# A change to a kernel

A Trainium2 kernel in raw Bass. Each change is traced through the code before it is run; then its result is given, and at the end why.

## The inputs

From the reference program:

~~~python
kernel_name = 'mk_conv_seq_d1_conv_nhwc768_1b4fcf'
_drawn_inputs = setup_inputs
def setup_inputs(seed: int = 0):
    np.random.seed(seed)
    _w = jnp.asarray
    def _rec_inputs():
        import jax
        import jax.numpy as jnp
        _gk = jax.random.key(seed)
        x = -4.65e-05 + 0.9999 * jax.random.normal(jax.random.fold_in(_gk, 1), (4, 128, 128, 768), jnp.float32)
        return x
    x = _rec_inputs()
    def _L0_conv_setup():
        import jax, jax.numpy as jnp
        import numpy as np
        HIDDEN = 768
        NUM_BLOCKS = 8
        BLOCK = HIDDEN // NUM_BLOCKS
        FACTOR = 1
        LAMBDA = 0.01
        SCALE = 0.02
        def _softshrink(v, lam):
            return jnp.sign(v) * jnp.maximum(jnp.abs(v) - lam, 0.0)
        key = jax.random.key(seed)
        k0, k1, k2, k3, k4 = jax.random.split(key, 5)
        B, H, W, C = (4, 128, 128, HIDDEN)
        x = jax.random.normal(k0, (B, H, W, C), dtype=jnp.float32)
        w1 = SCALE * jax.random.normal(k1, (2, NUM_BLOCKS, BLOCK, BLOCK * FACTOR), dtype=jnp.float32)
        b1 = SCALE * jax.random.normal(k2, (2, NUM_BLOCKS, BLOCK * FACTOR), dtype=jnp.float32)
        w2 = SCALE * jax.random.normal(k3, (2, NUM_BLOCKS, BLOCK * FACTOR, BLOCK), dtype=jnp.float32)
        b2 = SCALE * jax.random.normal(k4, (2, NUM_BLOCKS, BLOCK), dtype=jnp.float32)
        return {'x': x, 'w1': w1, 'b1': b1, 'w2': w2, 'b2': b2}
    _L0_conv_all = _L0_conv_setup()
    _L0_conv_in = {k: v for k, v in _L0_conv_all.items() if k in ('w1', 'b1', 'w2', 'b2', )}
    del _L0_conv_all
    return {
        "x": x,
        "L0_conv_w1": _L0_conv_in["w1"],
        "L0_conv_b1": _L0_conv_in["b1"],
        "L0_conv_w2": _L0_conv_in["w2"],
        "L0_conv_b2": _L0_conv_in["b2"],
    }
def setup_inputs(seed=0):
    import zlib
    import numpy as np
    out = dict(_drawn_inputs(seed))
    spreads = {}
    factors = {'L0_conv_b1': 8.0}
    for name, (base, spread) in spreads.items():
        noise = np.random.default_rng([zlib.crc32(name.encode()), seed]).standard_normal(out[name].shape)
        drawn = base * np.exp(spread * noise) if base else spread * noise
        out[name] = jnp.asarray(drawn.astype(out[name].dtype))
    for name, factor in factors.items():
        out[name] = (out[name] * factor).astype(out[name].dtype)
    return out
~~~

## The kernel

This version passes the check below. Parts that the changes do not touch are left out, as marked.

~~~python
from contextlib import ExitStack
import numpy as np
import concourse.bass as bass
from concourse import mybir
F32 = mybir.dt.float32
F32R = mybir.dt.float32r
ALU = mybir.AluOpType
ACT = mybir.ActivationFunctionType
IMAGES, SIZE, HIDDEN, BLOCKS = 4, 128, 768, 8
BLOCK = HIDDEN // BLOCKS
UNITS = IMAGES * BLOCKS
HALF = SIZE // 2
LAMBDA = 0.01
FW_EVEN, FW_ODD, FH, IH, IH_FIRST, FLIP_RE, FLIP_IM, IW_COS, IW_SIN = (slice(SIZE * i, SIZE * (i + 1)) for i in range(9))
GROUPS = [(1, 2, 3, 4), (0, None, HALF, None)] + [tuple(range(k, k + 4)) for k in range(5, HALF - 3, 4)]
GROUPS += [(HALF - 3, HALF - 2, HALF - 1, None)]
NS = len(GROUPS)
REAL = 1
PITCH = SIZE + 4
TILE_ROWS = 3 * SIZE // 4
MIDDLE = TILE_ROWS // 2
THIRD = BLOCK // 3
SPREAD = SIZE // 4
A_ROWS = 4
NA = TILE_ROWS // A_ROWS
CHUNK = 4
NQ = BLOCK // CHUNK
RING = 4
BATCH = 2
F_SLOTS = [(0, HALF + 1), (HALF + 1, SIZE)]
PIECES = [(1, 11), (12, 23), (24, 35), (36, 47)]
NP = len(PIECES)
FOLD_ROWS = 6
NFOLD = 2 * NP
A_ORDER = [g for t in range(NP) for b in range(3) for g in ((t, b), (2 * NP - 1 - t, b))]
def group_rows(t, b):
    if t < NP:
        return [12 * t + 3 * i + b for i in range(A_ROWS)]
    return [j if j < TILE_ROWS else MIDDLE for j in (12 * t + 3 * i + 3 - b for i in range(A_ROWS))]
# ... lines 40 to 45 left out
def image_row(j):
    return 4 * (j // 3) + (0, 1, 3)[j % 3]
# ... lines 48 to 55 left out
def sum_rows(b):
    own = [image_row(j) for j in range(TILE_ROWS)]
    spread = [4 * i + 2 for i in range(SPREAD)]
    last = spread[SPREAD // 2:]
    if b == 0:
        last = last[-1:] + last[:-1]
    return spread[:SPREAD // 2] + own + last
EARLY = 18
INNER = (48, 81)
SEGMENTS = [(0, 0, BLOCK, 0, 0), (0, BLOCK, SIZE, 1, 0), (1, 0, HALF, 1, SIZE - BLOCK), (1, HALF, SIZE, 0, 0),
            (2, 0, BLOCK - HALF, 0, HALF), (2, BLOCK - HALF, SIZE, 1, 0)]
W2_COLUMNS = [tile * 2 * BLOCK for tile, *_ in SEGMENTS]
NEGATED = [(BLOCK, SIZE, 0), (0, HALF, 2 * BLOCK), (BLOCK - HALF, HALF, 4 * BLOCK), (HALF, SIZE, 4 * BLOCK)]
# ... lines 69 to 91 left out
    parts = [even * scale, odd * scale, fh[slot_rows()], ih[:, sum_rows(1)], ih[:, sum_rows(0)], (np.eye(SIZE) + flip) / 2, (np.eye(SIZE) - flip) / 2,
             iw_cos * scale, iw_sin * scale]
    return np.concatenate(parts, axis=1).astype(np.float32)
def fourier_mlp(nc, x, w1, b1, w2, b2, dft, out):
    with ExitStack() as ctx:
        def sb(name, shape, dtype=F32):
            return ctx.enter_context(nc.sbuf_tensor(name, shape, dtype))
        def sem(name):
            return ctx.enter_context(nc.semaphore(name))
        xs = [sb(f"x{i}", [SIZE, TILE_ROWS, SIZE]) for i in range(2)]
        spectrum = sb("spectrum", [SIZE, SIZE * PITCH])
        U = spectrum[:, :].rearrange("p (s j) -> p s j", j=PITCH)
        whole = [sb(f"whole{i}", [SIZE, 2, SIZE, 2]) for i in range(2)]
# ... lines 105 to 110 left out
        sums_high, sums_low = (sb(f"sums_{x}", [SIZE, RING, SIZE, CHUNK], F32R) for x in ("high", "low"))
# ... lines 112 to 120 left out
        LOW_ROW = 32
# ... lines 122 to 126 left out
        psum = ctx.enter_context(nc.psum_tensor("psum", [SIZE, 8, 512], F32))
        def bank(i, p=SIZE, n=512):
            return psum[0:p, i, 0:n]
        E_BANKS, F_BANKS = 3, [0, 1, 7]
        AHEAD = 2
        def bank_a(at):
            return bank(2 + at if at < AHEAD else 4 + at % 4)
        def banks_b(s):
            return 6 if s == 1 else 0
        def bank_b(s, k):
            return bank(banks_b(s) + k // 2)[:, (k % 2) * 2 * BLOCK:(k % 2 + 1) * 2 * BLOCK]
        def both_b(s):
            return psum[:, banks_b(s):banks_b(s) + 2, 0:4 * BLOCK].rearrange("p y (i o) -> p i y o", i=2)
# ... lines 140 to 144 left out
        def rows_d(s):
            return 8 if None not in GROUPS[s] else 6
        def parts_d(s):
            return bank_d(s).rearrange("p q c -> p c q")[:, :, 0:rows_d(s)]
        bank_flip = bank(0, SIZE, 2 * BLOCK).rearrange("p (k c) -> p k c", k=2)
        def bank_e(q):
            return bank(4 + q % E_BANKS).rearrange("p (c h) -> p h c", h=SIZE)
        def bank_f(q):
            return bank(F_BANKS[q % len(F_BANKS)] if q < NQ - 1 else 0).rearrange("p (h c) -> p h c", c=CHUNK)
        def spread_sums(q):
            first = bank_f(q)[:, 0]
            return bass.AP(first.tensor, first.offset, [first.ap[0], [(SIZE - SPREAD // 2) * CHUNK, 2], [CHUNK, SPREAD // 2], [1, CHUNK]])
        def spread_part(t, q):
            b, c = divmod(q * CHUNK, THIRD)
            second = (MIDDLE, MIDDLE + 2, MIDDLE + 1)[b]
            first = t[:, b, BLOCK + c:BLOCK + c + CHUNK]
            return bass.AP(first.tensor, first.offset, [first.ap[0], [(second - b) * SIZE, 2], [3 * SIZE, SPREAD // 2], [1, CHUNK]])
        x_loaded = [[sem(f"x_loaded{i}_{p}") for p in range(NP)] for i in range(2)]
        half_set, x_halved = sem("half_set"), sem("x_halved")
# ... lines 164 to 166 left out
        W_LOADS = 7 + 3 * len(SEGMENTS) + 3
        W_SIGNS = 2 + len(NEGATED)
# ... lines 169 to 172 left out
        middle_done = sem("middle_done")
        u_zeroed = sem("u_zeroed")
        early_gathered, first_halved = sem("early_gathered"), sem("first_halved")
        whole_gathered, halved_gathered = sem("whole_gathered"), sem("halved_gathered")
        a_done, evens_copied, odds_copied = sem("a_done"), sem("evens_copied"), sem("odds_copied")
        b_done, b_copied = sem("b_done"), sem("b_copied")
        c_done, relu_done = sem("c_done"), sem("relu_done")
        d_done, excess_done, shrunk = sem("d_done"), sem("excess_done"), sem("shrunk")
        b2_split, seeded = sem("b2_split"), sem("seeded")
        flip_done, flip_copied = sem("flip_done"), sem("flip_copied")
        e_done, high_copied, low_copied = sem("e_done"), sem("high_copied"), sem("low_copied")
        f_done, f_added = sem("f_done"), sem("f_added")
        pool_steps, dve_sums = sem("pool_steps"), sem("dve_sums")
        unfold_even, unfolded = sem("unfold_even"), sem("unfolded")
        block = ctx.enter_context(nc.Block())
        PAIRS = UNITS // 2
        UNROLL = 2
        PER_IMAGE = BLOCKS // 2
        def channels(m, par):
            return bass.ds((m % PER_IMAGE) * (2 * BLOCK) + par * BLOCK, BLOCK)
        def pixels(t, m, par):
            return t[m // PER_IMAGE].rearrange("h w c -> w h c")[:, :, channels(m, par)]
        def mirrored(t, lo, hi):
            return t[:, TILE_ROWS - hi:TILE_ROWS - lo + 1, :][:, ::-1, :]
# ... lines 197 to 213 left out
        TRANSFERS = [14] + [12] * (NP - 1)
        def columns(s):
            return [k for k, kw in enumerate(GROUPS[s]) if kw is not None]
        def first_parts(lo, hi):
            j = 2 + 2 * GROUPS[0][0]
            return U[:, lo:hi, j:j + 8].rearrange("p s (y c r) -> p c y s r", y=2, c=2)
        def pairs(s):
            return 1 if GROUPS[s][1] is None else 2
        def evict_views(g):
            (t, b), (own, spread) = g, group_slots(*g)
            j = 2 if t < NP else 4
            third = U[b * THIRD:(b + 1) * THIRD, spread:spread + A_ROWS, j:j + SIZE]
            if g == (2 * NP - 1, 0):
                return U[0:BLOCK, own:own + A_ROWS - 1, j:j + SIZE], U[0:BLOCK, HALF:HALF + 1, 2:SIZE + 2], third
            return U[0:BLOCK, own:own + A_ROWS, j:j + SIZE], third
        @block.sync
        def _(sp):
# ... lines 231 to 233 left out
            def load_w(m, par):
                blk = (m % PER_IMAGE) * 2 + par
                def put(dst, src):
                    sp.dma_start(dst, src).then_inc(w_loaded[par], 16)
                put(w1_whole[par][0:BLOCK], w1[:, blk].rearrange("r i o -> i r o"))
                for t, lo, rows in ((w1_whole, BLOCK, slice(HALF, BLOCK)), (w1_halved, 0, slice(0, HALF)),
# ... lines 240 to 277 left out
            for par in range(2):
                for p in range(NP):
                    sp.wait_ge(x_stored[par][p], PAIRS * (16 * TRANSFERS[p]))
        @block.gpsimd
        def _(pool):
            def fold(m, par):
                t = xs[par]
                steps = (m * 2 + par - 1) * (2 * NFOLD)
                for i in range(NFOLD):
                    lo, hi = max(i * FOLD_ROWS, 1), i * FOLD_ROWS + (FOLD_ROWS - 1)
                    if i % 2 == 0:
                        pool.wait_ge(x_loaded[par][i // 2], (m + 1) * (16 * TRANSFERS[i // 2]))
                    up, down, twice = t[:, lo:hi + 1, :], mirrored(t, lo, hi), doubled[:, 0:hi + 1 - lo]
                    if i > 0:
                        pool.wait_ge(x_folded[par], m * NFOLD + i)
                    else:
                        ends, odd, twice_odd = t[:, 0:MIDDLE + 1:MIDDLE, 0:BLOCK], t[:, MIDDLE, BLOCK:], doubled[:, FOLD_ROWS - 1, BLOCK:]
                        pool.tensor_tensor(ends, ends, ends, ALU.add)
                        pool.tensor_tensor(twice_odd, odd, odd, ALU.add)
                        pool.tensor_tensor(t[:, 0, BLOCK:], t[:, 0, BLOCK:], odd, ALU.add)
                    pool.tensor_tensor(twice, down, down, ALU.add).then_inc(pool_steps, 1)
                    pool.tensor_tensor(up, up, down, ALU.add).then_inc(pool_steps, 1)
                    pool.wait_ge(pool_steps, steps + 2 * (i + 1))
                    if i == 0:
                        pool.tensor_tensor(odd, t[:, 0, BLOCK:], twice_odd, ALU.subtract)
                    pool.tensor_tensor(down, up, twice, ALU.subtract).then_inc(x_folded[par], 1)
            def halve(n, par):
                part = xs[par][:, :, BLOCK:]
                pool.wait_ge(a_done, n * NA + NA)
                pool.tensor_tensor(part, part, half[:, :].unsqueeze(2).broadcast_to([SIZE, TILE_ROWS, THIRD]),
                                   ALU.mult).then_inc(x_halved, 1)
            pool.memset(half[:, :], 0.5).then_inc(half_set, 1)
            pool.wait_ge(half_set, 1)
            halve(0, 0)
            fold(0, 1)
            with pool.Fori(1, PAIRS) as m:
                for par in range(2):
                    pool.wait_ge(x_folded[1 - par], (m + par) * NFOLD)
                    halve(m * 2 + par - 1, 1 - par)
                    fold(m, par)
            halve(UNITS - 1, 1)
        @block.scalar
        def _(act):
            def gather(s):
                w, h, first = whole[s % 2], halved[s % 2], GROUPS[s][0]
                if s == REAL:
                    re, im = (U[:, :, j:j + 2].rearrange("p s k -> p k s") for j in (2, SIZE + 2))
                    act.activation(w[0:BLOCK, :, :, 0], re[0:BLOCK], ACT.Copy)
                    act.activation(w[BLOCK:SIZE, :, :, 0], im[HALF:BLOCK], ACT.Copy).then_inc(whole_gathered, 1)
                    act.activation(h[0:HALF, :, 0], im[0:HALF, 0], ACT.Copy)
                    act.activation(h[HALF:SIZE, :, 0], im[0:HALF, 1], ACT.Copy).then_inc(halved_gathered, 1)
                    return
                j = 2 + 2 * first
                if s == 0:
                    parts = first_parts(*INNER)
                    act.activation(w[0:BLOCK, :, slice(*INNER)], parts[0:BLOCK, 0], ACT.Copy)
                    act.activation(w[BLOCK:SIZE, :, slice(*INNER)], parts[HALF:BLOCK, 1], ACT.Copy).then_inc(whole_gathered, 1)
                    return
                if GROUPS[s][3] is None:
                    act.activation(w[0:BLOCK, 0], U[0:BLOCK, :, j:j + 2], ACT.Copy)
                    act.activation(w[BLOCK:SIZE, 0], U[HALF:BLOCK, :, j + 2:j + 4], ACT.Copy)
                    act.activation(w[0:BLOCK, 1, :, 0], U[0:BLOCK, :, j + 4], ACT.Copy)
                    act.activation(w[BLOCK:SIZE, 1, :, 0], U[HALF:BLOCK, :, j + 5], ACT.Copy).then_inc(whole_gathered, 1)
                    act.activation(h[0:HALF], U[0:HALF, :, j + 2:j + 4], ACT.Copy)
                    act.activation(h[HALF:SIZE, :, 0], U[0:HALF, :, j + 5], ACT.Copy).then_inc(halved_gathered, 1)
                    return
                parts = U[:, :, j:j + 8].rearrange("p s (y c r) -> p c y s r", y=2, c=2)
                act.activation(w[0:BLOCK], parts[0:BLOCK, 0], ACT.Copy)
                act.activation(w[BLOCK:SIZE], parts[HALF:BLOCK, 1], ACT.Copy).then_inc(whole_gathered, 1)
                act.activation(h[0:HALF], parts[0:HALF, 1, 0], ACT.Copy)
                act.activation(h[HALF:SIZE], parts[0:HALF, 1, 1], ACT.Copy).then_inc(halved_gathered, 1)
            def forward(n):
                for at in range(0, NA, 2):
                    act.wait_ge(a_done, n * NA + (at + 1))
                    src = bank_a(at).rearrange("p (s j) -> p s j", s=A_ROWS)
                    rows, third = evict_views(A_ORDER[at])
                    act.activation(rows, src[0:BLOCK], ACT.Copy)
                    act.activation(third, src[BLOCK:], ACT.Copy).then_inc(evens_copied, 1)
            def layers(m, par, n):
                act.wait_ge(u_zeroed, n + 2)
                act.wait_ge(evens_copied, n * (NA // 2) + NA // 2)
                act.wait_ge(odds_copied, n * (NA // 2) + NA // 2)
                gather(0)
                act.wait_ge(w_loaded[par], (m + 1) * W_LOADS * 16)
                for s in range(NS + 2):
                    if s + 1 < NS:
                        if s >= 1:
                            act.wait_ge(b_done, n * NS + s)
                        gather(s + 1)
                    for stage in ("sums", "tiles") if s < NS else ("tiles", "sums"):
                        if stage == "sums" and s >= 2:
                            t = s - 2
                            act.wait_ge(d_done, n * NS + (t + 1))
                            if t >= 1:
                                act.wait_ge(shrunk, n * NS + t)
                            act.activation(excess[:, :, 0:rows_d(t)], parts_d(t), ACT.Relu,
                                           bias=over[:, 0:1]).then_inc(excess_done, 1)
                        if stage == "tiles" and 1 <= s <= NS:
                            t = s - 1
                            act.wait_ge(c_done, n * NS + (t + 1))
                            tiles = hidden[t % 2]
                            act.activation(tiles[:, 0, 0:pairs(t)], bank_c[:, 0, 0:pairs(t)], ACT.Relu,
                                           bias=b1t[par][:, 0:1]).then_inc(relu_done, 1)
                            k = pairs(t) if None not in GROUPS[t] else 1
                            act.activation(tiles[:, 1, 0:k], bank_c[:, 1, 0:k], ACT.Relu,
                                           bias=b1t[par][:, 2:3]).then_inc(relu_done, 1)
                act.wait_ge(flip_done, n + 1)
                act.activation(U[:, 0:BLOCK, SIZE + 2:].rearrange("p c k -> p k c"), bank_flip,
                               ACT.Copy).then_inc(flip_copied, 1)
            def inverse(n):
                for q in range(NQ):
                    act.wait_ge(e_done, n * NQ + (q + 1))
                    act.activation(sums_high[:, q % RING], bank_e(q), ACT.Copy).then_inc(high_copied, 1)
            with act.Fori(0, PAIRS // UNROLL) as loop:
                for unit in range(2 * UNROLL):
                    m, par = loop * UNROLL + unit // 2, unit % 2
                    n = m * 2 + par
                    forward(n)
                    layers(m, par, n)
                    inverse(n)
        @block.vector
        def _(dve):
            dve.memset(over[:, :], -LAMBDA).then_inc(padding_set, 1)
# ... lines 401 to 408 left out
            dve.wait_ge(iw_split, 1)
            dve.tensor_tensor(iw_low[:, :, :], iw, iw_high[:, :, :], ALU.subtract).then_inc(iw_split, 1)
            t = xs[0]
            for i, (lo, hi) in enumerate(PIECES):
                up, down = t[:, lo:hi + 1, :], mirrored(t, lo, hi)
                dve.wait_ge(x_loaded[0][i], 16 * TRANSFERS[i])
                if i == 0:
                    ends, odd = t[:, 0:MIDDLE + 1:MIDDLE, 0:BLOCK], t[:, MIDDLE, BLOCK:]
                    dve.tensor_tensor(ends, ends, ends, ALU.add)
                    dve.tensor_tensor(t[:, 0, BLOCK:], t[:, 0, BLOCK:], odd, ALU.add)
                dve.tensor_tensor(up, up, down, ALU.add).then_inc(dve_sums, 1)
                dve.wait_ge(dve_sums, i + 1)
                if i == 0:
                    dve.scalar_tensor_tensor(odd, odd, -2.0, t[:, 0, BLOCK:], op0=ALU.mult, op1=ALU.add)
                dve.scalar_tensor_tensor(down, down, -2.0, up, op0=ALU.mult, op1=ALU.add).then_inc(x_folded[0], 2)
            dve.memset(U[0:BLOCK, HALF + 1:SIZE, 2:4], 0.0).then_inc(u_zeroed, 1)
            def unfold_step(n, par, k):
                x_unit, (lo, hi) = xs[par], PIECES[k // 2]
                up, down = x_unit[:, lo:hi + 1, :], mirrored(x_unit, lo, hi)
                if k == 0:
                    dve.wait_ge(f_added, n * NQ + NQ)
                even, odd = x_unit[:, 0, BLOCK:], x_unit[:, MIDDLE, BLOCK:]
                if k % 2 == 0:
                    if k == 0:
                        dve.tensor_tensor(even, even, odd, ALU.add)
                    dve.tensor_tensor(up, up, down, ALU.add).then_inc(unfold_even, 1)
                else:
                    dve.wait_ge(unfold_even, n * NP + (k // 2 + 1))
                    if k == 1:
                        dve.scalar_tensor_tensor(odd, odd, -2.0, even, op0=ALU.mult, op1=ALU.add)
                    dve.scalar_tensor_tensor(down, down, -2.0, up, op0=ALU.mult, op1=ALU.add).then_inc(unfolded, 1)
            def prepare_step(m, par, k):
                n = m * 2 + par
                if k == 0:
                    dve.wait_ge(w_loaded[par], (m + 1) * W_LOADS * 16)
                if k < 2:
                    part = (w1_whole[par][BLOCK:SIZE, 0], w1_halved[par][:, 0])[k]
                    dve.tensor_scalar(part, part, -1.0, None, ALU.mult).then_inc(w_negated, 1)
                elif k < W_SIGNS:
                    lo, hi, col = NEGATED[k - 2]
                    part = w2t[par][lo:hi, col:col + BLOCK]
                    dve.tensor_scalar(part, part, -1.0, None, ALU.mult).then_inc(w_negated, 1)
                elif k == W_SIGNS:
                    dve.tensor_copy(b2_parts[0:1, :], b2t[par][0:1, :]).then_inc(b2_split, 1)
                elif k == W_SIGNS + 1:
                    dve.tensor_copy(b2_high[LOW_ROW:, :], b2t[par][LOW_ROW:, :]).then_inc(b2_split, 1)
                else:
                    dve.wait_ge(b2_split, n * 3 + 2)
                    dve.tensor_tensor(b2_parts[LOW_ROW:LOW_ROW + 1, :], b2t[par][LOW_ROW:, :], b2_high[LOW_ROW:, :],
                                      ALU.subtract).then_inc(b2_split, 1)
            PREPARE = W_SIGNS + 3
            def forward(n):
                dve.memset(U[0:BLOCK, 0:HALF + 1, SIZE + 2:SIZE + 4], 0.0).then_inc(u_zeroed, 1)
                for at in range(1, NA, 2):
                    dve.wait_ge(a_done, n * NA + (at + 1))
                    src = bank_a(at).rearrange("p (s j) -> p s j", s=A_ROWS)
                    views = evict_views(A_ORDER[at])
                    if len(views) == 3:
                        dve.tensor_copy(views[0], src[0:BLOCK, 0:A_ROWS - 1])
                        dve.tensor_copy(views[1], src[0:BLOCK, A_ROWS - 1:])
                    else:
                        dve.tensor_copy(views[0], src[0:BLOCK])
                    dve.tensor_copy(views[-1], src[BLOCK:]).then_inc(odds_copied, 1)
                    if at in (EARLY - 1, EARLY + 1):
                        dve.wait_ge(evens_copied, n * (NA // 2) + EARLY // 2)
                        dve.wait_ge(odds_copied, n * (NA // 2) + EARLY // 2)
                        lo, hi = (0, INNER[0]) if at < EARLY else (INNER[1], SIZE)
                        parts = first_parts(lo, hi)
                        dve.tensor_copy(whole[0][0:BLOCK, :, lo:hi], parts[0:BLOCK, 0])
                        dve.tensor_copy(whole[0][BLOCK:SIZE, :, lo:hi], parts[HALF:BLOCK, 1]).then_inc(early_gathered, 1)
                        for y in range(2):
                            dve.tensor_copy(halved[0][y * HALF:(y + 1) * HALF, lo:hi], parts[0:HALF, 1, y])
                dve.wait_ge(evens_copied, n * (NA // 2) + NA // 2)
                dve.wait_ge(odds_copied, n * (NA // 2) + NA // 2)
                parts = first_parts(*INNER)
                dve.tensor_copy(halved[0][0:HALF, slice(*INNER)], parts[0:HALF, 1, 0])
                dve.tensor_copy(halved[0][HALF:SIZE, slice(*INNER)], parts[0:HALF, 1, 1]).then_inc(first_halved, 1)
            def layers(m, par, n, first, last):
                for s in range(NS + 2):
                    if s < NS:
                        k = pairs(s)
                        dve.wait_ge(b_done, n * NS + (s + 1))
                        dve.tensor_copy(mixed[s % 2][:, 0:k], both_b(s)[:, 0:k]).then_inc(b_copied, 1)
                    for stage in ("sums", "tiles") if s < NS else ("tiles", "sums"):
                        if stage == "sums" and s >= 2:
                            t, rows = s - 2, rows_d(s - 2)
                            j = 2 + 2 * GROUPS[t][0]
                            dst = real_kw[:, :, :] if t == REAL else U[:, 0:BLOCK, j:j + rows]
                            dve.wait_ge(excess_done, n * NS + (t + 1))
                            dve.scalar_tensor_tensor(dst, parts_d(t), LAMBDA, excess[:, :, 0:rows], op0=ALU.add,
                                                     op1=ALU.min).then_inc(shrunk, 1)
                        if stage == "tiles" and 1 <= s <= NS:
                            t = s - 1
                            dve.wait_ge(c_done, n * NS + (t + 1))
                            dve.tensor_scalar(middle[t % 2][:, 0:pairs(t)], middle_c[:, 0:pairs(t)], b1t[par][:, 1:2], 0.0,
                                              ALU.add, ALU.max).then_inc(middle_done, 1)
                    if 2 <= s < NS:
                        k = rows_d(s) // 2
                        dve.wait_ge(shrunk, n * NS + (s - 1))
                        dve.tensor_copy(bank_d(s).rearrange("p (k r) c -> p k r c", r=2)[:, 0:k],
                                        b2_rows[par][:, :, :].unsqueeze(1).broadcast_to([SIZE, k, 2, BLOCK])).then_inc(seeded, 1)
                    if s < 2 * NP and not first:
                        unfold_step(n - 1, 1 - par, s)
                    if 2 * NP <= s < 2 * NP + PREPARE and not last:
                        prepare_step(m + par, 1 - par, s - 2 * NP)
            def inverse(par, n):
                x_unit = xs[par]
                for batch in range(0, NQ + BATCH, BATCH):
                    for q in range(batch, batch + BATCH):
                        if q < NQ:
                            dve.wait_ge(high_copied, n * NQ + (q + 1))
                            dve.tensor_tensor(sums_low[:, q % RING], bank_e(q), sums_high[:, q % RING],
                                              ALU.subtract).then_inc(low_copied, 1)
                    for q in range(batch - BATCH, batch):
                        if q >= 0:
                            dve.wait_ge(f_done, n * NQ + (q + 1))
                            part = x_unit[:, :, q * CHUNK:(q + 1) * CHUNK]
                            dve.scalar_tensor_tensor(part, part, 0.5, bank_f(q)[:, SPREAD // 2:SIZE - SPREAD // 2], op0=ALU.mult, op1=ALU.add)
                            part = spread_part(x_unit, q)
                            if q == 0:
                                dve.wait_ge(x_halved, n + 1)
                            dve.tensor_tensor(part, part, spread_sums(q), ALU.add).then_inc(f_added, 1)
            def turn(loop, first=False, last=False):
                for unit in range(2 * UNROLL):
                    m, par = loop * UNROLL + unit // 2, unit % 2
                    n = m * 2 + par
                    forward(n)
                    layers(m, par, n, first and unit == 0, last and unit == 2 * UNROLL - 1)
                    inverse(par, n)
            for k in range(PREPARE):
                prepare_step(0, 0, k)
            turn(0, first=True)
            with dve.Fori(1, PAIRS // UNROLL - 1) as loop:
                turn(loop)
            turn(PAIRS // UNROLL - 1, last=True)
            for k in range(2 * NP):
                unfold_step(UNITS - 1, 1, k)
        @block.tensor
        def _(pe):
            def mat(columns):
                return mats[:, columns]
            def stage_a(m, par, n, first, end):
                for at, g in list(enumerate(A_ORDER))[first:end]:
                    if at % (NA // NP) == 0:
                        pe.wait_ge(x_folded[par], m * NFOLD + 2 * (at // (NA // NP) + 1))
                    if at >= AHEAD + 4:
                        pe.wait_ge(odds_copied if at % 2 else evens_copied, n * (NA // 2) + (at // 2 - 1))
                    if at == 3:
                        pe.wait_ge(f_added, n * NQ)
                    for i, j in enumerate(group_rows(*g)):
                        last = pe.matmul(bank_a(at)[:, i * SIZE:(i + 1) * SIZE], xs[par][:, j, :],
                                         mat(FW_EVEN if g[0] < NP else FW_ODD), start=True, stop=True)
                        if j == MIDDLE:
                            last = pe.matmul(bank_a(at)[0:BLOCK, i * SIZE:(i + 1) * SIZE], xs[par][:, j, 0:BLOCK],
                                             mat(FW_EVEN), start=True, stop=True)
                    last.then_inc(a_done, 1)
            def stage_b_whole(par, n, s):
                if s == 0:
                    pe.wait_ge(w_negated, (n + 1) * W_SIGNS)
                    pe.wait_ge(f_added, n * NQ)
                    pe.wait_ge(early_gathered, n * 2 + 2)
                elif s >= 2:
                    pe.wait_ge(b_copied, n * NS + (s if s > 2 else 1))
                pe.wait_ge(whole_gathered, n * NS + (s + 1))
                for k in columns(s):
                    pe.matmul(bank_b(s, k), whole[s % 2][:, k // 2, :, k % 2], w1_whole[par][:, :, :].rearrange("p r o -> p (r o)"),
                              start=k % 2 == 0, stop=False, skip_group_check=True)
            def stage_b_halved(par, n, s):
# ... lines 577 to 580 left out
                for i in range(2):
                    for y in range(2):
                        if i + 2 * y in columns(s):
                            rows = slice(y * HALF, (y + 1) * HALF)
                            last = pe.matmul(bank_b(s, i + 2 * y), halved[s % 2][rows, :, i],
                                             w1_halved[par][rows, :, :].rearrange("p r o -> p (r o)"),
                                             start=False, stop=True, skip_group_check=True)
                last.then_inc(b_done, 1)
            def stage_c(n, s):
                pe.wait_ge(b_copied, n * NS + (s + 1))
                if s >= 1:
                    pe.wait_ge(relu_done, n * (2 * NS) + 2 * s)
                    pe.wait_ge(middle_done, n * NS + s)
                for i in range(pairs(s)):
                    flat = mixed[s % 2][:, i].rearrange("p y o -> p (y o)")
                    out = [bank_c[:, 0, i], middle_c[:, i], bank_c[:, 1, i]]
                    for tile in range(3 if i + 2 in columns(s) else 2):
                        last = pe.matmul(out[tile], flat[:, tile * SIZE:(tile + 1) * SIZE], mat(FH), start=True, stop=True)
                last.then_inc(c_done, 1)
            def sums_d(s, k):
                return bank_d(s)[:, 2 * k:2 * k + 2]
# ... lines 602 to 619 left out
            def stage_d_middle(par, n, s):
                pe.wait_ge(middle_done, n * NS + (s + 1))
                for i in range(2):
                    for y in range(2):
                        if i + 2 * y in columns(s):
                            rows = slice(y * HALF, (y + 1) * HALF)
                            last = pe.matmul(sums_d(s, i + 2 * y), middle[s % 2][rows, i], w2_tile(par, rows, 1),
                                             start=False, stop=True, skip_group_check=True)
                last.then_inc(d_done, 1)
            def flip(n):
                pe.wait_ge(b_copied, n * NS + NS)
                pe.wait_ge(shrunk, n * NS + (REAL + 1))
                pe.matmul(bank_flip, mat(FLIP_RE), real_kw[:, :, 0::4].rearrange("p c k -> p k c"), start=True, stop=False)
                pe.matmul(bank_flip, mat(FLIP_IM), real_kw[:, :, 1::4].rearrange("p c k -> p k c"), start=False, stop=True).then_inc(flip_done, 1)
            def stage_e(n, q):
                if q == 0:
                    pe.wait_ge(shrunk, n * NS + NS)
                    pe.wait_ge(flip_copied, n + 1)
                if q >= E_BANKS:
                    pe.wait_ge(low_copied, n * NQ + (q - E_BANKS + 1))
                for i in range(CHUNK):
                    last = pe.matmul(bank_e(q)[:, :, i], U[:, q * CHUNK + i, 4:], mat(IH_FIRST if q * CHUNK < THIRD else IH), start=True, stop=True)
                last.then_inc(e_done, 1)
            def stage_f(n, q):
                pe.wait_ge(low_copied, n * NQ + (q + 1))
                if q == NQ - 1:
                    pe.wait_ge(f_added, n * NQ + (NQ - 2))
                elif q >= len(F_BANKS):
                    pe.wait_ge(f_added, n * NQ + (q - len(F_BANKS) + 1))
                for j, (lo, hi) in enumerate(F_SLOTS):
                    high, low, out = sums_high[:, q % RING, lo:hi], sums_low[:, q % RING, lo:hi], bank_f(q)[:, lo:hi]
                    pe.matmul(out, iw_high[:, j], high, start=True, stop=False)
                    pe.matmul(out, iw_high[:, j], low, start=False, stop=False)
                    last = pe.matmul(out, iw_low[:, j], high, start=False, stop=True)
                last.then_inc(f_done, 1)
            def layers(par, n):
                for s in range(NS + 2):
                    if s < NS:
                        stage_b_whole(par, n, s)
                    if s == NS:
                        flip(n)
                        stage_c(n, NS - 1)
                    if s >= 2:
                        stage_d_outer(par, n, s - 2)
                        stage_d_middle(par, n, s - 2)
                    if s < NS:
                        stage_b_halved(par, n, s)
                    if 1 <= s < NS:
                        stage_c(n, s - 1)
            def inverse(n):
                for batch in range(0, NQ + BATCH, BATCH):
                    for q in range(batch, batch + BATCH):
                        if q < NQ:
                            stage_e(n, q)
                    for q in range(batch - BATCH, batch):
                        if q >= 0:
                            stage_f(n, q)
            pe.wait_ge(iw_split, 2)
            pe.wait_ge(mats_loaded, 16)
            pe.wait_ge(padding_set, 5)
            with pe.Fori(0, PAIRS // UNROLL) as loop:
                for unit in range(2 * UNROLL):
                    m, par = loop * UNROLL + unit // 2, unit % 2
                    n = m * 2 + par
                    stage_a(m, par, n, AHEAD if unit else 0, NA)
                    layers(par, n)
                    if unit + 1 < 2 * UNROLL:
                        stage_a(m + par, 1 - par, n + 1, 0, AHEAD)
                    inverse(n)
INPUTS = ["x", "L0_conv_w1", "L0_conv_b1", "L0_conv_w2", "L0_conv_b2"]
def kernel(**inputs):
    import concourse.bacc as bacc
    from concourse.bass_utils import run_bass_kernel_spmd
    nc = bacc.Bacc("TRN2", target_bir_lowering=False, num_devices=1, dynamic_dma_scratch_size=1024)
    arrays = {name: np.ascontiguousarray(inputs[name]) for name in INPUTS}
    arrays["dft"] = constants()
    args = [nc.dram_tensor(name, a.shape, F32, kind="ExternalInput").ap() for name, a in arrays.items()]
    out = nc.dram_tensor("out", arrays["x"].shape, F32, kind="ExternalOutput").ap()
    fourier_mlp(nc, *args, out)
    result = run_bass_kernel_spmd(nc, [arrays], core_ids=[0])
    return result.results[0]["out"]
~~~

## The check

Each version is built for the chip and then run in the instruction-level simulator with its race detector on. The run must end, and the outputs must be finite and agree with the reference within bounds. A version can fail by a data race, a semaphore race, a deadlock, NaN or inf, wrong values, a read of memory that it has not written, or a refusal by the build. The simulator fills memory that was never written with NaN and refuses most reads of bytes that still belong to an earlier tile. The race detector takes semaphore waits and drains, with what follows from them, as order. Queue order serves between TensorE's matmuls and transposes, except in the row-tile case below; on another engine it does not order a compute instruction's write after an earlier compute instruction's read, whatever the distance. It also counts as data races, when nothing orders them, two engines on one PSUM bank and 32-partition quadrant, reads included; two matmuls from different row tiles of one tiling mode into one bank and quadrant; and two Pool instructions in which different Q7 cores both read or both write the same 16 partitions, the cores being counted from each operand's start partition. A wait on an engine's compute instruction covers its earlier compute instructions. Most reads of SBUF or PSUM bytes last written under another tensor's name are refused, padding included.

## Change 1, to the kernel above

~~~diff
--- before.py
+++ after.py
@@ -27,6 +27,8 @@
 NQ = BLOCK // CHUNK
 RING = 4
 BATCH = 2
+LATE = 2
+NF = NQ - LATE
 F_SLOTS = [(0, HALF + 1), (HALF + 1, SIZE)]
 PIECES = [(1, 11), (12, 23), (24, 35), (36, 47)]
 NP = len(PIECES)
@@ -60,6 +62,8 @@
     if b == 0:
         last = last[-1:] + last[:-1]
     return spread[:SPREAD // 2] + own + last
+A_ACT = [at for at in range(NA) if at % 2 == 0 or at == NA - 3]
+A_DVE = [at for at in range(NA) if at not in A_ACT]
 EARLY = 18
 INNER = (48, 81)
 SEGMENTS = [(0, 0, BLOCK, 0, 0), (0, BLOCK, SIZE, 1, 0), (1, 0, HALF, 1, SIZE - BLOCK), (1, HALF, SIZE, 0, 0),
@@ -150,7 +154,7 @@
         def bank_e(q):
             return bank(4 + q % E_BANKS).rearrange("p (c h) -> p h c", h=SIZE)
         def bank_f(q):
-            return bank(F_BANKS[q % len(F_BANKS)] if q < NQ - 1 else 0).rearrange("p (h c) -> p h c", c=CHUNK)
+            return bank(F_BANKS[q % len(F_BANKS)] if q < NF else 2 + q - NF).rearrange("p (h c) -> p h c", c=CHUNK)
         def spread_sums(q):
             first = bank_f(q)[:, 0]
             return bass.AP(first.tensor, first.offset, [first.ap[0], [(SIZE - SPREAD // 2) * CHUNK, 2], [CHUNK, SPREAD // 2], [1, CHUNK]])
@@ -174,14 +178,14 @@
         u_zeroed = sem("u_zeroed")
         early_gathered, first_halved = sem("early_gathered"), sem("first_halved")
         whole_gathered, halved_gathered = sem("whole_gathered"), sem("halved_gathered")
-        a_done, evens_copied, odds_copied = sem("a_done"), sem("evens_copied"), sem("odds_copied")
+        a_done, act_copied, dve_copied = sem("a_done"), sem("act_copied"), sem("dve_copied")
         b_done, b_copied = sem("b_done"), sem("b_copied")
         c_done, relu_done = sem("c_done"), sem("relu_done")
         d_done, excess_done, shrunk = sem("d_done"), sem("excess_done"), sem("shrunk")
         b2_split, seeded = sem("b2_split"), sem("seeded")
         flip_done, flip_copied = sem("flip_done"), sem("flip_copied")
         e_done, high_copied, low_copied = sem("e_done"), sem("high_copied"), sem("low_copied")
-        f_done, f_added = sem("f_done"), sem("f_added")
+        f_done, f_added, f_late_added = sem("f_done"), sem("f_added"), sem("f_late_added")
         pool_steps, dve_sums = sem("pool_steps"), sem("dve_sums")
         unfold_even, unfolded = sem("unfold_even"), sem("unfolded")
         block = ctx.enter_context(nc.Block())
@@ -329,9 +333,7 @@
                     return
                 j = 2 + 2 * first
                 if s == 0:
-                    parts = first_parts(*INNER)
-                    act.activation(w[0:BLOCK, :, slice(*INNER)], parts[0:BLOCK, 0], ACT.Copy)
-                    act.activation(w[BLOCK:SIZE, :, slice(*INNER)], parts[HALF:BLOCK, 1], ACT.Copy).then_inc(whole_gathered, 1)
+                    act.activation(w[0:BLOCK, :, slice(*INNER)], first_parts(*INNER)[0:BLOCK, 0], ACT.Copy).then_inc(whole_gathered, 1)
                     return
                 if GROUPS[s][3] is None:
                     act.activation(w[0:BLOCK, 0], U[0:BLOCK, :, j:j + 2], ACT.Copy)
@@ -347,16 +349,16 @@
                 act.activation(h[0:HALF], parts[0:HALF, 1, 0], ACT.Copy)
                 act.activation(h[HALF:SIZE], parts[0:HALF, 1, 1], ACT.Copy).then_inc(halved_gathered, 1)
             def forward(n):
-                for at in range(0, NA, 2):
+                for at in A_ACT:
                     act.wait_ge(a_done, n * NA + (at + 1))
                     src = bank_a(at).rearrange("p (s j) -> p s j", s=A_ROWS)
                     rows, third = evict_views(A_ORDER[at])
                     act.activation(rows, src[0:BLOCK], ACT.Copy)
-                    act.activation(third, src[BLOCK:], ACT.Copy).then_inc(evens_copied, 1)
+                    act.activation(third, src[BLOCK:], ACT.Copy).then_inc(act_copied, 1)
             def layers(m, par, n):
                 act.wait_ge(u_zeroed, n + 2)
-                act.wait_ge(evens_copied, n * (NA // 2) + NA // 2)
-                act.wait_ge(odds_copied, n * (NA // 2) + NA // 2)
+                act.wait_ge(act_copied, (n + 1) * len(A_ACT))
+                act.wait_ge(dve_copied, (n + 1) * len(A_DVE))
                 gather(0)
                 act.wait_ge(w_loaded[par], (m + 1) * W_LOADS * 16)
                 for s in range(NS + 2):
@@ -388,13 +390,20 @@
                 for q in range(NQ):
                     act.wait_ge(e_done, n * NQ + (q + 1))
                     act.activation(sums_high[:, q % RING], bank_e(q), ACT.Copy).then_inc(high_copied, 1)
-            with act.Fori(0, PAIRS // UNROLL) as loop:
+            def body(loop, unit, last=False):
+                m, par = loop * UNROLL + (unit + 1) // 2, (unit + 1) % 2
+                n = m * 2 + par
+                inverse(n - 1)
+                forward(n)
+                layers(m, par, n)
+            forward(0)
+            layers(0, 0, 0)
+            with act.Fori(0, PAIRS // UNROLL - 1) as loop:
                 for unit in range(2 * UNROLL):
-                    m, par = loop * UNROLL + unit // 2, unit % 2
-                    n = m * 2 + par
-                    forward(n)
-                    layers(m, par, n)
-                    inverse(n)
+                    body(loop, unit)
+            for unit in range(2 * UNROLL - 1):
+                body(PAIRS // UNROLL - 1, unit, last=unit == 2 * UNROLL - 2)
+            inverse(UNITS - 1)
         @block.vector
         def _(dve):
             dve.memset(over[:, :], -LAMBDA).then_inc(padding_set, 1)
@@ -426,7 +435,8 @@
                 x_unit, (lo, hi) = xs[par], PIECES[k // 2]
                 up, down = x_unit[:, lo:hi + 1, :], mirrored(x_unit, lo, hi)
                 if k == 0:
-                    dve.wait_ge(f_added, n * NQ + NQ)
+                    dve.wait_ge(f_added, n * NF + NF)
+                    dve.wait_ge(f_late_added, n * LATE + LATE)
                 even, odd = x_unit[:, 0, BLOCK:], x_unit[:, MIDDLE, BLOCK:]
                 if k % 2 == 0:
                     if k == 0:
@@ -459,7 +469,7 @@
             PREPARE = W_SIGNS + 3
             def forward(n):
                 dve.memset(U[0:BLOCK, 0:HALF + 1, SIZE + 2:SIZE + 4], 0.0).then_inc(u_zeroed, 1)
-                for at in range(1, NA, 2):
+                for at in A_DVE:
                     dve.wait_ge(a_done, n * NA + (at + 1))
                     src = bank_a(at).rearrange("p (s j) -> p s j", s=A_ROWS)
                     views = evict_views(A_ORDER[at])
@@ -468,19 +478,20 @@
                         dve.tensor_copy(views[1], src[0:BLOCK, A_ROWS - 1:])
                     else:
                         dve.tensor_copy(views[0], src[0:BLOCK])
-                    dve.tensor_copy(views[-1], src[BLOCK:]).then_inc(odds_copied, 1)
+                    dve.tensor_copy(views[-1], src[BLOCK:]).then_inc(dve_copied, 1)
                     if at in (EARLY - 1, EARLY + 1):
-                        dve.wait_ge(evens_copied, n * (NA // 2) + EARLY // 2)
-                        dve.wait_ge(odds_copied, n * (NA // 2) + EARLY // 2)
+                        dve.wait_ge(act_copied, n * len(A_ACT) + EARLY // 2)
+                        dve.wait_ge(dve_copied, n * len(A_DVE) + EARLY // 2)
                         lo, hi = (0, INNER[0]) if at < EARLY else (INNER[1], SIZE)
                         parts = first_parts(lo, hi)
                         dve.tensor_copy(whole[0][0:BLOCK, :, lo:hi], parts[0:BLOCK, 0])
                         dve.tensor_copy(whole[0][BLOCK:SIZE, :, lo:hi], parts[HALF:BLOCK, 1]).then_inc(early_gathered, 1)
                         for y in range(2):
                             dve.tensor_copy(halved[0][y * HALF:(y + 1) * HALF, lo:hi], parts[0:HALF, 1, y])
-                dve.wait_ge(evens_copied, n * (NA // 2) + NA // 2)
-                dve.wait_ge(odds_copied, n * (NA // 2) + NA // 2)
+                dve.wait_ge(act_copied, (n + 1) * len(A_ACT))
+                dve.wait_ge(dve_copied, (n + 1) * len(A_DVE))
                 parts = first_parts(*INNER)
+                dve.tensor_copy(whole[0][BLOCK:SIZE, :, slice(*INNER)], parts[HALF:BLOCK, 1]).then_inc(early_gathered, 1)
                 dve.tensor_copy(halved[0][0:HALF, slice(*INNER)], parts[0:HALF, 1, 0])
                 dve.tensor_copy(halved[0][HALF:SIZE, slice(*INNER)], parts[0:HALF, 1, 1]).then_inc(first_halved, 1)
             def layers(m, par, n, first, last):
@@ -511,50 +522,63 @@
                         unfold_step(n - 1, 1 - par, s)
                     if 2 * NP <= s < 2 * NP + PREPARE and not last:
                         prepare_step(m + par, 1 - par, s - 2 * NP)
+            def add(par, n, q):
+                x_unit = xs[par]
+                dve.wait_ge(f_done, n * NQ + (q + 1))
+                part = x_unit[:, :, q * CHUNK:(q + 1) * CHUNK]
+                dve.scalar_tensor_tensor(part, part, 0.5, bank_f(q)[:, SPREAD // 2:SIZE - SPREAD // 2], op0=ALU.mult, op1=ALU.add)
+                part = spread_part(x_unit, q)
+                if q == 0:
+                    dve.wait_ge(x_halved, n + 1)
+                dve.tensor_tensor(part, part, spread_sums(q), ALU.add).then_inc(f_added if q < NF else f_late_added, 1)
             def inverse(par, n):
-                x_unit = xs[par]
-                for batch in range(0, NQ + BATCH, BATCH):
+                for batch in range(0, NQ, BATCH):
                     for q in range(batch, batch + BATCH):
-                        if q < NQ:
-                            dve.wait_ge(high_copied, n * NQ + (q + 1))
-                            dve.tensor_tensor(sums_low[:, q % RING], bank_e(q), sums_high[:, q % RING],
-                                              ALU.subtract).then_inc(low_copied, 1)
+                        dve.wait_ge(high_copied, n * NQ + (q + 1))
+                        dve.tensor_tensor(sums_low[:, q % RING], bank_e(q), sums_high[:, q % RING],
+                                          ALU.subtract).then_inc(low_copied, 1)
                     for q in range(batch - BATCH, batch):
                         if q >= 0:
-                            dve.wait_ge(f_done, n * NQ + (q + 1))
-                            part = x_unit[:, :, q * CHUNK:(q + 1) * CHUNK]
-                            dve.scalar_tensor_tensor(part, part, 0.5, bank_f(q)[:, SPREAD // 2:SIZE - SPREAD // 2], op0=ALU.mult, op1=ALU.add)
-                            part = spread_part(x_unit, q)
-                            if q == 0:
-                                dve.wait_ge(x_halved, n + 1)
-                            dve.tensor_tensor(part, part, spread_sums(q), ALU.add).then_inc(f_added, 1)
-            def turn(loop, first=False, last=False):
-                for unit in range(2 * UNROLL):
-                    m, par = loop * UNROLL + unit // 2, unit % 2
-                    n = m * 2 + par
-                    forward(n)
-                    layers(m, par, n, first and unit == 0, last and unit == 2 * UNROLL - 1)
-                    inverse(par, n)
+                            add(par, n, q)
+            def forward_next(n, m, par):
+                forward(n)
+                for q in range(NF, NQ):
+                    add(1 - par, n - 1, q)
+            def body(loop, unit, last=False):
+                m, par = loop * UNROLL + (unit + 1) // 2, (unit + 1) % 2
+                n = m * 2 + par
+                inverse(1 - par, n - 1)
+                forward_next(n, m, par)
+                layers(m, par, n, False, last)
             for k in range(PREPARE):
                 prepare_step(0, 0, k)
-            turn(0, first=True)
-            with dve.Fori(1, PAIRS // UNROLL - 1) as loop:
-                turn(loop)
-            turn(PAIRS // UNROLL - 1, last=True)
+            forward(0)
+            layers(0, 0, 0, True, False)
+            with dve.Fori(0, PAIRS // UNROLL - 1) as loop:
+                for unit in range(2 * UNROLL):
+                    body(loop, unit)
+            for unit in range(2 * UNROLL - 1):
+                body(PAIRS // UNROLL - 1, unit, last=unit == 2 * UNROLL - 2)
+            inverse(1, UNITS - 1)
+            for q in range(NF, NQ):
+                add(1, UNITS - 1, q)
             for k in range(2 * NP):
                 unfold_step(UNITS - 1, 1, k)
         @block.tensor
         def _(pe):
             def mat(columns):
                 return mats[:, columns]
-            def stage_a(m, par, n, first, end):
+            def stage_a(m, par, n, first, end, end_of=None):
                 for at, g in list(enumerate(A_ORDER))[first:end]:
                     if at % (NA // NP) == 0:
                         pe.wait_ge(x_folded[par], m * NFOLD + 2 * (at // (NA // NP) + 1))
                     if at >= AHEAD + 4:
-                        pe.wait_ge(odds_copied if at % 2 else evens_copied, n * (NA // 2) + (at // 2 - 1))
-                    if at == 3:
-                        pe.wait_ge(f_added, n * NQ)
+                        if at % 2 == 0:
+                            pe.wait_ge(act_copied, n * len(A_ACT) + (at // 2 - 1))
+                        else:
+                            pe.wait_ge(dve_copied, n * len(A_DVE) + (at // 2 - 1))
+                    if at == 3 and end_of is not None:
+                        pe.wait_ge(f_added, end_of * NF + (NF - 1))
                     for i, j in enumerate(group_rows(*g)):
                         last = pe.matmul(bank_a(at)[:, i * SIZE:(i + 1) * SIZE], xs[par][:, j, :],
                                          mat(FW_EVEN if g[0] < NP else FW_ODD), start=True, stop=True)
@@ -565,8 +589,8 @@
             def stage_b_whole(par, n, s):
                 if s == 0:
                     pe.wait_ge(w_negated, (n + 1) * W_SIGNS)
-                    pe.wait_ge(f_added, n * NQ)
-                    pe.wait_ge(early_gathered, n * 2 + 2)
+                    pe.wait_ge(f_added, n * NF)
+                    pe.wait_ge(early_gathered, (n + 1) * 3)
                 elif s >= 2:
                     pe.wait_ge(b_copied, n * NS + (s if s > 2 else 1))
                 pe.wait_ge(whole_gathered, n * NS + (s + 1))
@@ -588,6 +612,8 @@
                 last.then_inc(b_done, 1)
             def stage_c(n, s):
                 pe.wait_ge(b_copied, n * NS + (s + 1))
+                if s == 0:
+                    pe.wait_ge(f_late_added, n * LATE)
                 if s >= 1:
                     pe.wait_ge(relu_done, n * (2 * NS) + 2 * s)
                     pe.wait_ge(middle_done, n * NS + s)
@@ -642,10 +668,8 @@
                 last.then_inc(e_done, 1)
             def stage_f(n, q):
                 pe.wait_ge(low_copied, n * NQ + (q + 1))
-                if q == NQ - 1:
-                    pe.wait_ge(f_added, n * NQ + (NQ - 2))
-                elif q >= len(F_BANKS):
-                    pe.wait_ge(f_added, n * NQ + (q - len(F_BANKS) + 1))
+                if len(F_BANKS) <= q < NF:
+                    pe.wait_ge(f_added, n * NF + (q - len(F_BANKS) + 1))
                 for j, (lo, hi) in enumerate(F_SLOTS):
                     high, low, out = sums_high[:, q % RING, lo:hi], sums_low[:, q % RING, lo:hi], bank_f(q)[:, lo:hi]
                     pe.matmul(out, iw_high[:, j], high, start=True, stop=False)
@@ -667,25 +691,35 @@
                     if 1 <= s < NS:
                         stage_c(n, s - 1)
             def inverse(n):
-                for batch in range(0, NQ + BATCH, BATCH):
+                for batch in range(0, NQ, BATCH):
                     for q in range(batch, batch + BATCH):
-                        if q < NQ:
-                            stage_e(n, q)
+                        stage_e(n, q)
                     for q in range(batch - BATCH, batch):
                         if q >= 0:
                             stage_f(n, q)
+            def late(n):
+                for q in range(NF, NQ):
+                    stage_f(n, q)
+            def body(loop, unit):
+                m, par = loop * UNROLL + unit // 2, unit % 2
+                n = m * 2 + par
+                layers(par, n)
+                stage_a(m + par, 1 - par, n + 1, 0, AHEAD)
+                inverse(n)
+                stage_a(m + par, 1 - par, n + 1, AHEAD, NA, end_of=n)
+                late(n)
             pe.wait_ge(iw_split, 2)
             pe.wait_ge(mats_loaded, 16)
             pe.wait_ge(padding_set, 5)
-            with pe.Fori(0, PAIRS // UNROLL) as loop:
+            stage_a(0, 0, 0, 0, NA)
+            with pe.Fori(0, PAIRS // UNROLL - 1) as loop:
                 for unit in range(2 * UNROLL):
-                    m, par = loop * UNROLL + unit // 2, unit % 2
-                    n = m * 2 + par
-                    stage_a(m, par, n, AHEAD if unit else 0, NA)
-                    layers(par, n)
-                    if unit + 1 < 2 * UNROLL:
-                        stage_a(m + par, 1 - par, n + 1, 0, AHEAD)
-                    inverse(n)
+                    body(loop, unit)
+            for unit in range(2 * UNROLL - 1):
+                body(PAIRS // UNROLL - 1, unit)
+            layers(1, UNITS - 1)
+            inverse(UNITS - 1)
+            late(UNITS - 1)
 INPUTS = ["x", "L0_conv_w1", "L0_conv_b1", "L0_conv_w2", "L0_conv_b2"]
 def kernel(**inputs):
     import concourse.bacc as bacc
~~~

### Trace

1. Hunks in order.
   - LATE = 2 and NF = 22 are added (NQ = 96/4 = 24).
   - A_ACT and A_DVE split the 24 groups of stage A.
   - bank_f sends q = 22, 23 to banks 2, 3.
   - Semaphores: act_copied and dve_copied replace evens/odds, and f_late_added is new.
   - ACT: gather(0) loses its second activation, forward loops over A_ACT, and the loop is rotated into a prologue, `body` and a tail.
   - DVE: unfold_step waits on both add semaphores, forward loops over A_DVE and copies whole[0][BLOCK:SIZE] for INNER (third early_gathered), and the adds of q = 22, 23 move after the next forward.
   - PE: stage_a has new wait values and `end_of`, stage_b_whole and stage_c wait on new counts, and stage_f drops its wait for the last q.
   - PE order becomes layers(n), A(n+1) groups 0..1, inverse(n), A(n+1) groups 2..23, late(n).

2. Split of the groups. NA = 96/4 = 24. A_ACT is 0, 2, ..., 22 plus 21, which is 13 entries, sorted with 21 before 22. A_DVE is 1, 3, ..., 19, 23, which is 11. Does the three-view group land on ACT, which unpacks two? A_ORDER starts (0,0), (7,0), so (2*NP-1, 0) is at = 1, on DVE. The unpack `rows, third = ...` is fine for at = 21.

3. Stage A bank reuse. bank_a is 2, 3 for at = 0, 1, then 6, 7, 4, 5 repeating from at = 2.
   - at = 6 (bank 6) waits act_copied for 2 entries, at 0 and 2; the earlier user of bank 6 is 2.
   - at = 21 (bank 5) waits dve_copied 9, entries 1..17; the previous user is 17.
   - at = 22 waits act_copied 10, entries 0..18; the previous user is 18.
   - at = 23 waits dve_copied 10, entries 1..19; the previous user is 19.
   
   Moving 21 to ACT disturbs none of these, since it is past every counted prefix. The EARLY waits of 9 and 9 cover at 0..17, as before.

4. Gather of group 0. DVE increments early_gathered at at = 17, at at = 19, and once after all copies: 3 per unit. PE waits (n+1)*3. whole_gathered still gets one increment for s = 0. DVE waits both full counts, 13 and 11 per unit, before reading U. The reads and writes are SBUF copies at partition starts 96 and 64, the same shapes ACT had. This closes.

5. Does the rotated order wait in a circle? For n = 0, A(0) on PE needs x_folded; ACT and DVE run forward(0) and layers(0), then inverse(0). PE's inverse(0) runs e0..e23 and f0..f21, and DVE's inverse(0) adds q = 0..21, then does forward(1). PE's A(1) groups 6..23 need copies from forward(1), of which DVE's follow those adds. PE then issues late(0), and DVE adds 22, 23 after forward(1). stage_f(22) needs low_copied 23, already produced. No cycle shows. The Pool's halve(n) needs a_done of unit n only, finished before inverse(n). The unit counts also agree: the Fori gives (PAIRS//UNROLL - 1)*4 bodies, 3 more follow, then the last unit.

6. Late F banks. bank_f(22) = 2 and bank_f(23) = 3. Those banks held at = 0 and 1 of A(n+1); PE passed act_copied 2 (at 6) and dve_copied 2 (at 7: 7//2 - 1 = 2, entries 1 and 3), so both were read. Ring slots 22%4 = 2 and 23%4 = 3 are next written in inverse(n+1), behind e_done of that unit, which follows late(n) on PE. The TensorE completes in program order by the Trainium skill's TensorE page, so the overwrite is ordered. stage_c(0) waits f_late_added n*LATE. bank_c and bank_d placement is partly left out, so nothing further is claimed there.

7. U across units. forward(n+1) writes U while stage_e(n) read it. ACT's inverse waits e_done for all 24 first, and DVE's waits high_copied for all 24, which follows e_done. Both are ordered.

8. Banks at the seam from inverse(n) to A(n+1) groups 2 onward. E banks: `bank(4 + q % E_BANKS)`, so e21 is bank 4, e22 bank 5, e23 bank 4 + 2 = 6. The last trip of PE's inverse is batch = 22: e22, e23, f20, f21, with no batch 24 any more. The next PE instruction is stage_a at = 2, with bank_a(2) = 4 + 2 = 6. So does anything hold at = 2 until bank 6 has been read by ACT (`sums_high[:, q % RING], bank_e(q)`) and DVE (`bank_e(q), sums_high`) for q = 23?
   - Waits inside stage_a for at = 2: 2 % 6 is nonzero, so no x_folded wait; 2 < AHEAD + 4, so no copy wait; at is not 3, so no f_added wait.
   - f21 waits low_copied n*24 + 22, which is the subtract of q = 21.
   - f21 also waits f_added n*22 + 19, the add of q = 18. On DVE that add sits in batch 20, before the subtracts of q = 22 and 23.
   - f20 waits low_copied 21 and f_added 18. e23 waits low_copied 21.
   
   None reaches the 24th low_copied or high_copied. ACT's read of e23 starts only after e_done 24, incremented by e23's last matmul, and nothing PE waits on afterwards depends on it.

9. Was this formerly closed? The previous last batch ran f22 and f23, and f23 waits low_copied n*24 + 24, before stage A's at = 2. Moving those two into late(n) took that wait past stage A. The at = 3 wait, f_added for 21 adds (q = 20, after the subtracts of 22 and 23 in DVE's batch 22), would cover bank 6, but it stands after at = 2's four-row matmuls.

10. Neighbouring banks. at = 3 in bank 7: f20 is bank F_BANKS[20%3] = 7 and its add is the 21st, so it is covered. at = 4 in bank 4: e21's subtract is covered by low_copied 22. at = 5 in bank 5: e22's subtract is covered after the at = 3 wait. Only bank 6 is open.

11. Effect. at = 2's matmuls write all 128 partitions of bank 6 while ACT and DVE still have to read e23 there. The Trainium skill's PSUM page states that two engines on one bank and quadrant at once is a collision that the chip does not arbitrate. PE's queue order says nothing about ACT or DVE reads. The first occurrence is the seam between units 0 and 1. The values of channels 92..95 could also be spoiled, but the unordered access is met first. The wait counts otherwise agree and no cycle was found, so a data race on PSUM bank 6 is forecast.

Verdict before the run: it fails with a data race (chance of passing: 4 in 100).

### Result

The version failed with a data race.

~~~text
PsumBankConflict: PSUM bank conflict (core 0): Activation READ(psum) and the earlier PE WRITE(psum) both use PSUM bank 6, partitions 0-31, and nothing orders them: the earlier instruction is PE instruction #702 and engine Activation is only synchronized with PE instructions through #686.
Prior Instruction I-9006 :  PE Matmult out=[dt.float32@psum_set+3456:[[4096, 128], [1, 128]]] in=[dt.float32@mats_set:[[896, 128], [1, 128]], dt.float32@x1_set+1280:[[12288, 128], [1, 128]]] start_tensor_calc=True stop_tensor_calc=True tile_size=(128, 128) tile_position=(0, 0)  update:S[a_done]++1
Current Instruction I-2109 : ACT Activation wait:S[e_done]>=R[Activation_tmp_2106] out=[dt.float32r@sums_high_set+1536:[[2048, 128], [1, 512]]] in=[dt.float32@psum_set+3072:[[4096, 128], [1, 128], [128, 4]], 0, 1, 0] func=ActivationFunctionType.Copy  update:S[high_copied]++1
~~~

## Trying a fix

Step 8 found this. PE #702 is the bank 6 matmul of `at` = 2, reading row 10 of x1; the Activation read at psum+3072 is `bank_e(23)`. A PE wait on unit `end_of`'s 24th `low_copied` covers both readers, since that subtract waits for `high_copied`.

~~~diff
--- before.py
+++ after.py
@@ -578,4 +578,6 @@
                         else:
                             pe.wait_ge(dve_copied, n * len(A_DVE) + (at // 2 - 1))
+                    if at == 2 and end_of is not None:
+                        pe.wait_ge(low_copied, end_of * NQ + NQ)
                     if at == 3 and end_of is not None:
                         pe.wait_ge(f_added, end_of * NF + (NF - 1))
~~~

The new wait stands before the first matmul into bank 6. The 24th subtract needs `e_done` 24 and adds only up to q = 19, all issued earlier on PE, so no cycle arises; the count is 24 per unit. Banks 4, 5 and 7 stay covered by the wait at `at` = 3. The remaining risk is a second race hidden by the first, likely around the left-out placement of `bank_c` and `bank_d` beside the late sums in banks 2 and 3. Chance of passing: 85 in 100.

The patched version passed the check.

The pass confirms that the wait for unit `end_of`'s 24th `low_copied` closes the race on bank 6 and brings no cycle; the patched version was not run on a chip. It cures the fault with the order that e23's readers need, and gives up the overlap of the `at` = 2 matmuls with those reads. Moving the `f_added` wait up to `at` = 2 would cover them too. The feared second race did not appear.

## Why change 1 failed

The check's rule decides: two engines on one PSUM bank and 32-partition quadrant need an order between them, and PE's queue order supplies none against ACT or DVE. In the passing kernel f23's wait for `low_copied` n*24 + 24 stood before stage A's `at` = 2. The Trainium skill's PSUM page reports collisions and wrong reads on trn2, so a chip is exposed too (not run).

The trace in hindsight. The forecast was right and by the true cause. Step 8 decided it, by finding that none of PE's last waits in `inverse` reaches e23's readers; step 9 named the wait that was lost. Both findings hold. The last clause of step 8, that nothing PE waits on afterwards depends on ACT's read of e23, is true only as far as `at` = 2: the `f_added` wait at `at` = 3 does depend on it, as step 9 shows. The result confirms the bank 6 seam between units 0 and 1. Step 6 left the placement of `bank_c` and `bank_d` open because of left-out lines; the patched version's pass supports it only under the check. No second fault was named.

To carry over. When the tail of a software pipeline is moved behind the next unit's first writes, list the semaphore waits inside the moved calls and check, bank by bank, that each first write still waits for the last reader of that PSUM bank.
